# A change to a kernel

A Trainium2 kernel in raw Bass. Each change is traced through the code before it is run; then its result is given, and at the end why.

## The inputs

From the reference program:

~~~python
kernel_name = 'mk_dlrm_tower_d1_rec_r8_5defe3'
~~~

The reference program's inputs, by name, type and shape:

~~~text
r_bottom_output: float32 [512, 128]
ids: int32 [512, 26]
tbl_0: float32 [125000, 128]
tbl_1: float32 [12500, 128]
tbl_2: float32 [1000, 128]
tbl_3: float32 [12500, 128]
tbl_4: float32 [12500, 128]
tbl_5: float32 [1000, 128]
tbl_6: float32 [12500, 128]
tbl_7: float32 [12500, 128]
tbl_8: float32 [1250, 128]
tbl_9: float32 [1000, 128]
tbl_10: float32 [12500, 128]
tbl_11: float32 [1000, 128]
tbl_12: float32 [1250, 128]
tbl_13: float32 [1000, 128]
tbl_14: float32 [1250, 128]
tbl_15: float32 [12500, 128]
tbl_16: float32 [1250, 128]
tbl_17: float32 [12500, 128]
tbl_18: float32 [1000, 128]
tbl_19: float32 [1250, 128]
tbl_20: float32 [1000, 128]
tbl_21: float32 [1250, 128]
tbl_22: float32 [1000, 128]
tbl_23: float32 [1000, 128]
tbl_24: float32 [1250, 128]
tbl_25: float32 [1250, 128]
W_top1: float32 [479, 512]
b_top1: float32 [512]
W_top2: float32 [512, 256]
b_top2: float32 [256]
W_top3: float32 [256, 1]
~~~

## The kernel

This version passes the check below.

~~~python
from contextlib import ExitStack
import concourse.bass as bass
from concourse import mybir
FP32 = mybir.dt.float32
ALU = mybir.AluOpType
ACT = mybir.ActivationFunctionType
def dlrm_program(nc, bottom, ids, tables, W1, b1, W2, b2, W3, y_out):
    P = 128
    B, D = bottom.shape
    TABLES = len(tables)
    F = TABLES + 1
    TILES = B // P
    FS = 32
    GS = P // FS
    GROUPS = P // GS
    H1, H2 = W2.shape
    N1, N2 = H1 // P, H2 // P
    TU = 4
    xunits = [list(range(f, min(f + TU, F))) for f in range(0, F, TU)]
    NX = len(xunits)
    XA = [u for u in range(NX) if u % 2 == 0]
    XV = [u for u in range(NX) if u % 2 == 1]
    GB = 4
    GU = 2 * GB
    NG = GROUPS // GU
    CH = 3
    rows = [F - 1 - CH * m for m in range(F // CH)]
    first_row = [sum(rows[:m]) for m in range(len(rows))]
    KZ = sum(rows)
    ctx = ExitStack()
    with ctx:
        def sb(name, shape, dt=FP32):
            return ctx.enter_context(nc.sbuf_tensor(name, shape, dt))
        def pb(name, shape):
            return ctx.enter_context(nc.psum_tensor(name, shape, FP32))
        def sem(name):
            return ctx.enter_context(nc.semaphore(name))
        idx = sb("idx", [P, TILES, TABLES], mybir.dt.int32)
        feat = sb("feat", [P, TILES, F, D])
        featT = sb("featT", [D, B, FS])
        bottomT = sb("bottomT", [D, B])
        ident = sb("ident", [P, P])
        z = sb("z", [F, 2, F, P])
        zT = sb("zT", [P, 2, CH, P])
        w1z = sb("w1z", [P, CH, H1])
        w1b = sb("w1b", [D, H1])
        w2 = sb("w2", [P, N1, H2])
        w3 = sb("w3", [P, N2])
        b1c = sb("b1c", [P, N1])
        b2c = sb("b2c", [P, N2])
        h1 = sb("h1", [P, N1, P])
        h2 = sb("h2", [P, N2, P])
        y = sb("y", [1, B])
        psX = [pb(f"psX{i}", [P, TU, P]) for i in range(2)]
        psG = [pb(f"psG{i}", [P, 2, 512]) for i in range(2)]
        psL = [pb(f"psL{i}", [P, 4, P]) for i in range(2)]
        idx_in = sem("idx_in")
        bottom_in = sem("bottom_in")
        rows_in = [[sem(f"rows_in_{t}_{u}") for u in range(NX)] for t in range(TILES)]
        w1_zeroed = sem("w1_zeroed")
        weights_in = sem("weights_in")
        ident_zeroed = sem("ident_zeroed")
        ident_made = sem("ident_made")
        pads_zeroed = sem("pads_zeroed")
        xposed = sem("xposed")
        xcopied_a = sem("xcopied_a")
        xcopied_v = sem("xcopied_v")
        gram_done = sem("gram_done")
        zcopied_a = sem("zcopied_a")
        zcopied_v = sem("zcopied_v")
        packed = [sem(f"packed_{i}") for i in range(2)]
        l1_done = sem("l1_done")
        h1_a = sem("h1_a")
        h1_v = sem("h1_v")
        l2_done = sem("l2_done")
        h2_a = sem("h2_a")
        h2_v = sem("h2_v")
        l3_done = sem("l3_done")
        y_made = sem("y_made")
        y_out_done = sem("y_out_done")
        block = ctx.enter_context(nc.Block())
        PACKS = len(rows)
        def gram_block(n, s):
            v = psG[n % 2][FS * s:FS * s + F, :, 0:GB * GS * F]
            return v.rearrange("i k (g s j) -> i s j k g", g=GB, s=GS)[:, s]
        def z_block(t, n, s):
            b0 = GS * GU * (n % NG)
            v = z[:, t % 2, :, b0:b0 + GS * GU].rearrange("i j (k g s) -> i s j k g", k=2, s=GS)
            return v[:, s]
        @block.sync
        def _(sp):
            sp.dma_start(idx[:], ids.rearrange("(t p) f -> p t f", p=P)).then_inc(idx_in, 16)
            sp.dma_start(feat[:, :, 0, :], bottom.rearrange("(t p) d -> p t d", p=P)).then_inc(bottom_in, 16)
            sp.dma_start(w1b[:], W1[W1.shape[0] - D:, :]).then_inc(weights_in, 16)
            sp.dma_start(w2[:], W2.rearrange("(k p) n -> p k n", p=P)).then_inc(weights_in, 16)
            with nc.allow_non_contiguous_dma(reason="a bias or a weight column over partitions"):
                sp.dma_start(w3[:], W3.rearrange("(k p) o -> p (k o)", p=P)).then_inc(weights_in, 16)
                sp.dma_start(b1c[:], b1.rearrange("(k p) -> p k", p=P)).then_inc(weights_in, 16)
                sp.dma_start(b2c[:], b2.rearrange("(k p) -> p k", p=P)).then_inc(weights_in, 16)
            sp.wait_ge(w1_zeroed, 1)
            start = 0
            for i in range(F - 1):
                n = F - 1 - i
                p0 = first_row[i // CH] + rows[i // CH] - n
                sp.dma_start(w1z[p0:p0 + n, i % CH, :], W1[start:start + n, :]).then_inc(weights_in, 16)
                start += n
            for t in range(TILES):
                sp.wait_ge(zcopied_a, 2 * NG * (t + 1))
                sp.wait_ge(zcopied_v, 2 * NG * (t + 1))
                if t >= 2:
                    sp.wait_ge(l1_done, t - 1)
                for m in range(PACKS):
                    sp.dma_start(zT[first_row[m]:first_row[m] + rows[m], t % 2, :, :],
                                 z[CH * m + 1:F, t % 2, CH * m:CH * m + CH, :]).then_inc(packed[t % 2], 16)
            sp.wait_ge(y_made, TILES)
            sp.dma_start(y_out.rearrange("b o -> o b"), y[0:1, :]).then_inc(y_out_done, 16)
            sp.wait_ge(y_out_done, 16)
        @block.gpsimd
        def _(pool):
            nc.gpsimd.memset(ident[:], 0.0).then_inc(ident_zeroed, 1)
            pool.wait_ge(ident_zeroed, 1)
            nc.gpsimd.affine_select(out=ident[:], in_=ident[:], compare_op=ALU.not_equal, fill=1.0, base=0,
                                    pattern=[[-1, P]], channel_multiplier=1).then_inc(ident_made, 1)
            pool.wait_ge(idx_in, 16)
            for t in range(TILES):
                for u, unit in enumerate(xunits):
                    for f in unit:
                        if f:
                            nc.gpsimd.indirect_dma_start(
                                feat[:, t, f, :], None, tables[f - 1],
                                bass.IndirectOffsetOnAxis(idx[:, t, f - 1:f], 0)).then_inc(rows_in[t][u], 16)
        @block.tensor
        def _(pe):
            pe.wait_ge(ident_made, 1)
            pe.wait_ge(bottom_in, 16)
            for t in range(TILES):
                for u, unit in enumerate(xunits):
                    n = NX * t + u
                    pe.wait_ge(rows_in[t][u], 16 * sum(f > 0 for f in unit))
                    if n >= 2:
                        before = (n - 2) % NX
                        done, mine = (xcopied_a, XA) if before in XA else (xcopied_v, XV)
                        pe.wait_ge(done, len(mine) * ((n - 2) // NX) + mine.index(before) + 1)
                    for k, f in enumerate(unit):
                        last = nc.tensor.transpose(psX[n % 2][:, k, :], feat[:, t, f, :], ident[:])
                    last.then_inc(xposed, 1)
                pe.wait_ge(xcopied_a, len(XA) * (t + 1))
                pe.wait_ge(xcopied_v, len(XV) * (t + 1))
                if t == 0:
                    pe.wait_ge(pads_zeroed, 1)
                for v in range(NG):
                    n = NG * t + v
                    if n >= 2:
                        pe.wait_ge(zcopied_a, 2 * (n - 1))
                        pe.wait_ge(zcopied_v, 2 * (n - 1))
                    for g in range(GU):
                        out = psG[n % 2][:, g // GB, (g % GB) * GS * F:(g % GB + 1) * GS * F]
                        b0 = P * t + GS * (GU * v + g)
                        last = nc.tensor.matmul(out, featT[:, b0:b0 + GS, :].rearrange("d s f -> d (s f)"),
                                                featT[:, b0:b0 + GS, 0:F], start=True, stop=True)
                    last.then_inc(gram_done, 1)
                if t == 0:
                    pe.wait_ge(weights_in, 16 * (5 + F - 1))
                if t >= 1:
                    pe.wait_ge(h2_a, t)
                    pe.wait_ge(y_made, t)
                pe.wait_ge(packed[t % 2], 16 * PACKS * (t // 2 + 1))
                for o in range(N1):
                    for c in range(CH):
                        nc.tensor.matmul(psL[o // 2][:, o % 2, :], w1z[0:KZ, c, P * o:P * (o + 1)], zT[0:KZ, t % 2, c, :],
                                         start=(c == 0), stop=False)
                    last = nc.tensor.matmul(psL[o // 2][:, o % 2, :], w1b[:, P * o:P * (o + 1)],
                                            bottomT[:, P * t:P * (t + 1)], start=False, stop=True)
                last.then_inc(l1_done, 1)
                pe.wait_ge(h1_a, 2 * (t + 1))
                pe.wait_ge(h1_v, 2 * (t + 1))
                for o in range(N2):
                    for c in range(N1):
                        last = nc.tensor.matmul(psL[o][:, 2, :], w2[:, c, P * o:P * (o + 1)],
                                                h1[:, c, :], start=(c == 0), stop=(c == N1 - 1))
                last.then_inc(l2_done, 1)
                pe.wait_ge(h2_a, t + 1)
                pe.wait_ge(h2_v, t + 1)
                for c in range(N2):
                    last = nc.tensor.matmul(psL[1][0:1, 3, :], w3[:, c:c + 1], h2[:, c, :],
                                            start=(c == 0), stop=(c == N2 - 1))
                last.then_inc(l3_done, 1)
        def featT_slots(t, unit):
            return featT[:, P * t:P * (t + 1), unit[0]:unit[-1] + 1]
        @block.scalar
        def _(act):
            for t in range(TILES):
                for u in XA:
                    n = NX * t + u
                    act.wait_ge(xposed, n + 1)
                    k = len(xunits[u])
                    if u == 0:
                        nc.scalar.activation(bottomT[:, P * t:P * (t + 1)], psX[n % 2][:, 0, :], ACT.Copy)
                    nc.scalar.activation(featT_slots(t, xunits[u]),
                                         psX[n % 2][:, 0:k, :].rearrange("d f b -> d b f"),
                                         ACT.Copy).then_inc(xcopied_a, 1)
                for v in range(NG):
                    n = NG * t + v
                    act.wait_ge(gram_done, n + 1)
                    if v == 0 and t >= 2:
                        act.wait_ge(packed[t % 2], 16 * PACKS * (t // 2))
                    for s in (0, 1):
                        nc.scalar.activation(z_block(t, n, s), gram_block(n, s), ACT.Copy).then_inc(zcopied_a, 1)
                act.wait_ge(l1_done, t + 1)
                if t == 0:
                    act.wait_ge(weights_in, 16 * (5 + F - 1))
                for o in (0, 1):
                    nc.scalar.activation(h1[:, o, :], psL[o // 2][:, o % 2, :], ACT.Relu, bias=b1c[:, o:o + 1]).then_inc(h1_a, 1)
                act.wait_ge(l2_done, t + 1)
                nc.scalar.activation(h2[:, 0, :], psL[0][:, 2, :], ACT.Relu, bias=b2c[:, 0:1]).then_inc(h2_a, 1)
        @block.vector
        def _(dve):
            nc.vector.memset(w1z[:], 0.0).then_inc(w1_zeroed, 1)
            nc.vector.memset(featT[:, :, F:FS], 0.0).then_inc(pads_zeroed, 1)
            for t in range(TILES):
                for u in XV:
                    n = NX * t + u
                    dve.wait_ge(xposed, n + 1)
                    k = len(xunits[u])
                    nc.vector.tensor_copy(featT_slots(t, xunits[u]),
                                          psX[n % 2][:, 0:k, :].rearrange("d f b -> d b f")).then_inc(xcopied_v, 1)
                for v in range(NG):
                    n = NG * t + v
                    dve.wait_ge(gram_done, n + 1)
                    if v == 0 and t >= 2:
                        dve.wait_ge(packed[t % 2], 16 * PACKS * (t // 2))
                    for s in (2, 3):
                        nc.vector.tensor_copy(z_block(t, n, s), gram_block(n, s)).then_inc(zcopied_v, 1)
                dve.wait_ge(l1_done, t + 1)
                if t == 0:
                    dve.wait_ge(weights_in, 16 * (5 + F - 1))
                for o in (2, 3):
                    nc.vector.tensor_scalar(h1[:, o, :], psL[o // 2][:, o % 2, :], b1c[:, o:o + 1], 0.0,
                                            ALU.add, ALU.max).then_inc(h1_v, 1)
                dve.wait_ge(l2_done, t + 1)
                nc.vector.tensor_scalar(h2[:, 1, :], psL[1][:, 2, :], b2c[:, 1:2], 0.0,
                                        ALU.add, ALU.max).then_inc(h2_v, 1)
                dve.wait_ge(l3_done, t + 1)
                nc.vector.tensor_copy(y[0:1, P * t:P * (t + 1)], psL[1][0:1, 3, :]).then_inc(y_made, 1)
def kernel(**inputs):
    import numpy as _np
    import concourse.bacc as _bacc
    from concourse import mybir as _mybir
    from concourse.bass_utils import run_bass_kernel_spmd as _run
    nc = _bacc.Bacc("TRN2", target_bir_lowering=False, num_devices=1)
    table_names = [f"tbl_{i}" for i in range(26)]
    arrays, args = {}, {}
    for name in ["r_bottom_output", "ids", *table_names, "W_top1", "b_top1", "W_top2", "b_top2", "W_top3"]:
        a = _np.ascontiguousarray(inputs[name])
        arrays[f"in_{name}"] = a
        args[name] = nc.dram_tensor(f"in_{name}", a.shape, _mybir.dt.from_np(a.dtype), kind="ExternalInput").ap()
    y = nc.dram_tensor("out_y", (inputs["ids"].shape[0], 1), _mybir.dt.float32, kind="ExternalOutput").ap()
    dlrm_program(nc, args["r_bottom_output"], args["ids"], [args[n] for n in table_names], args["W_top1"],
                 args["b_top1"], args["W_top2"], args["b_top2"], args["W_top3"], y)
    r = _run(nc, [arrays], core_ids=[0])
    return r.results[0]["out_y"]
~~~

## The check

Each version is built for the chip and then run in the instruction-level simulator with its race detector on. The run must end, and the outputs must be finite and agree with the reference within bounds. A version can fail by a data race, a semaphore race, a deadlock, NaN or inf, wrong values, a read of memory that it has not written, or a refusal by the build. The simulator fills memory that was never written with NaN and refuses most reads of bytes that still belong to an earlier tile. The race detector takes semaphore waits and drains, with what follows from them, as order. Queue order serves between TensorE's matmuls and transposes, except in the row-tile case below; on another engine it does not order a compute instruction's write after an earlier compute instruction's read, whatever the distance. It also counts as data races, when nothing orders them, two engines on one PSUM bank and 32-partition quadrant, reads included; two matmuls from different row tiles of one tiling mode into one bank and quadrant; and two Pool instructions in which different Q7 cores both read or both write the same 16 partitions, the cores being counted from each operand's start partition. A wait on an engine's compute instruction covers its earlier compute instructions. Most reads of SBUF or PSUM bytes last written under another tensor's name are refused, padding included.

## Change 1, to the kernel above

~~~diff
--- before.py
+++ after.py
@@ -2,6 +2,8 @@
 import concourse.bass as bass
 from concourse import mybir
 FP32 = mybir.dt.float32
+FP32R = mybir.dt.float32r
+INT32 = mybir.dt.int32
 ALU = mybir.AluOpType
 ACT = mybir.ActivationFunctionType
 def dlrm_program(nc, bottom, ids, tables, W1, b1, W2, b2, W3, y_out):
@@ -15,18 +17,72 @@
     GROUPS = P // GS
     H1, H2 = W2.shape
     N1, N2 = H1 // P, H2 // P
+    NR = 8
+    small = [f for f in range(1, F) if tables[f - 1].shape[0] <= NR * P]
+    Q = tables[small[0] - 1].shape[0] // NR
+    assert all(tables[f - 1].shape[0] == NR * Q for f in small)
+    BY_ACT = [2 if j % 2 else 1 for j in range(len(small))]
+    slots = [1, 2, 3, 0] + list(range(4, F))
+    slot_of = {f: s for s, f in enumerate(slots)}
+    LATE = 3
+    gathered = [f for f in range(F) if f not in small]
+    xunits = [[0, 4, 5], [7, 8], [9, 11, 13], [15, 16, 17], [18, 20, 22], [25, 26], [1, 2]]
+    assert sorted(sum(xunits, [])) == gathered
+    NX = len(xunits)
     TU = 4
-    xunits = [list(range(f, min(f + TU, F))) for f in range(0, F, TU)]
-    NX = len(xunits)
-    XA = [u for u in range(NX) if u % 2 == 0]
-    XV = [u for u in range(NX) if u % 2 == 1]
+    order = [f for unit in xunits for f in unit]
+    place = {f: k for k, f in enumerate(order)}
     GB = 4
     GU = 2 * GB
     NG = GROUPS // GU
+    gunits = [(t, GU * v, GU, 0, F) for t in range(TILES - 1) for v in range(NG)]
+    gunits += [(TILES - 1, GU * v, GU, LATE, F) for v in range(NG)]
+    gunits += [(TILES - 1, 0, GROUPS, 0, LATE)]
     CH = 3
     rows = [F - 1 - CH * m for m in range(F // CH)]
     first_row = [sum(rows[:m]) for m in range(len(rows))]
     KZ = sum(rows)
+    PACKS = len(rows)
+    def w1_row(f, g):
+        return f * (F - 1) - f * (f - 1) // 2 + g - f - 1
+    def w1_pieces():
+        pieces = []
+        for i in range(F - 1):
+            p0 = first_row[i // CH] - (CH * (i // CH) + 1)
+            for j in range(i + 1, F):
+                r = w1_row(min(slots[i], slots[j]), max(slots[i], slots[j]))
+                last = pieces[-1] if pieces else None
+                if last and last[2] == i % CH and last[3] + last[1] == p0 + j and last[0] + last[1] == r:
+                    pieces[-1] = (last[0], last[1] + 1, last[2], last[3])
+                else:
+                    pieces.append((r, 1, i % CH, p0 + j))
+        return pieces
+    W1P = w1_pieces()
+    WEIGHTS = 5 + len(W1P)
+    plan = [("ids", 0), ("ids", 1)]
+    for j in range(len(small)):
+        plan.append(("small", j))
+        if j + 2 < len(small):
+            plan.append(("ids", j + 2))
+        if j >= 4:
+            plan += [("xpose", 0, u) for u in range(2 * (j - 4), min(2 * (j - 3), NX))]
+    plan += [("gram", 0)] + [("xpose", 1, u) for u in range(NX)] + [("layers", 0)]
+    for t in range(1, TILES - 1):
+        plan += [("gram", t)]
+        if t + 1 < TILES - 1:
+            plan += [("xpose", t + 1, u) for u in range(NX)]
+        plan += [("layers", t)]
+    last = TILES - 1
+    plan = [x for x in plan if x != ("layers", last - 1)]
+    plan += [("xpose", last, u) for u in range(NX - 1)] + [("gram", last), ("layers", last - 1),
+             ("xpose", last, NX - 1), ("gram late", last), ("layers", last)]
+    xsteps = [x for x in plan if x[0] in ("ids", "small", "xpose")]
+    def copier(x):
+        return "dve" if x[0] == "xpose" and x[2] % 2 else "act"
+    def copies_by(engine, x):
+        return sum(copier(y) == engine for y in xsteps[:xsteps.index(x) + 1])
+    def fills(x):
+        return sum(y[0] != "small" for y in xsteps[:xsteps.index(x) + 1])
     ctx = ExitStack()
     with ctx:
         def sb(name, shape, dt=FP32):
@@ -35,11 +91,22 @@
             return ctx.enter_context(nc.psum_tensor(name, shape, FP32))
         def sem(name):
             return ctx.enter_context(nc.semaphore(name))
-        idx = sb("idx", [P, TILES, TABLES], mybir.dt.int32)
-        feat = sb("feat", [P, TILES, F, D])
+        idx = sb("idx", [P, TILES, TABLES], INT32)
+        ids_r = sb("ids_r", [P, TILES, TABLES], FP32R)
+        ident = sb("ident", [P, P])
+        ident_r = sb("ident_r", [P, P], FP32R)
+        row_int = sb("row_int", [P, NR], INT32)
+        row = sb("row", [P, NR])
+        minus_row = sb("minus_row", [P, NR])
+        feat = sb("feat", [P, 2, len(order), D])
+        whole = sb("whole", [Q, 2, NR, D])
+        hi = sb("hi", [Q, 2, NR, D], FP32R)
+        lo = sb("lo", [Q, 2, NR, D], FP32R)
+        ids_all = sb("ids_all", [P, 2, B])
+        distance = sb("distance", [P, B])
+        onehot = sb("onehot", [P, NR, B], FP32R)
         featT = sb("featT", [D, B, FS])
         bottomT = sb("bottomT", [D, B])
-        ident = sb("ident", [P, P])
         z = sb("z", [F, 2, F, P])
         zT = sb("zT", [P, 2, CH, P])
         w1z = sb("w1z", [P, CH, H1])
@@ -55,14 +122,24 @@
         psG = [pb(f"psG{i}", [P, 2, 512]) for i in range(2)]
         psL = [pb(f"psL{i}", [P, 4, P]) for i in range(2)]
         idx_in = sem("idx_in")
-        bottom_in = sem("bottom_in")
+        bottom_in = [sem(f"bottom_in_{i}") for i in range(2)]
         rows_in = [[sem(f"rows_in_{t}_{u}") for u in range(NX)] for t in range(TILES)]
+        whole_in = [sem(f"whole_in_{i}") for i in range(2)]
         w1_zeroed = sem("w1_zeroed")
         weights_in = sem("weights_in")
         ident_zeroed = sem("ident_zeroed")
         ident_made = sem("ident_made")
+        row_numbered = sem("row_numbered")
+        row_made = sem("row_made")
+        ids_r_made = sem("ids_r_made")
         pads_zeroed = sem("pads_zeroed")
-        xposed = sem("xposed")
+        hi_made = sem("hi_made")
+        lo_made = sem("lo_made")
+        distance_made = sem("distance_made")
+        onehot_a = sem("onehot_a")
+        onehot_v = sem("onehot_v")
+        onehot_used = sem("onehot_used")
+        xfilled = sem("xfilled")
         xcopied_a = sem("xcopied_a")
         xcopied_v = sem("xcopied_v")
         gram_done = sem("gram_done")
@@ -78,99 +155,164 @@
         l3_done = sem("l3_done")
         y_made = sem("y_made")
         y_out_done = sem("y_out_done")
+        xcopied = {"act": xcopied_a, "dve": xcopied_v}
         block = ctx.enter_context(nc.Block())
-        PACKS = len(rows)
         def gram_block(n, s):
-            v = psG[n % 2][FS * s:FS * s + F, :, 0:GB * GS * F]
-            return v.rearrange("i k (g s j) -> i s j k g", g=GB, s=GS)[:, s]
-        def z_block(t, n, s):
-            b0 = GS * GU * (n % NG)
-            v = z[:, t % 2, :, b0:b0 + GS * GU].rearrange("i j (k g s) -> i s j k g", k=2, s=GS)
-            return v[:, s]
+            _, _, products, j0, j1 = gunits[n]
+            part = psG[n % 2][FS * s:FS * s + F]
+            if products == GU:
+                v = part[:, :, 0:GB * GS * (j1 - j0)]
+                return v.rearrange("i k (g s j) -> i s j k g", g=GB, s=GS)[:, s]
+            v = part[:, 0, 0:products * GS * (j1 - j0)]
+            return v.rearrange("i (g s j) -> i s j g", g=products, s=GS)[:, s]
+        def z_block(n, s):
+            t, g0, products, j0, j1 = gunits[n]
+            v = z[:, t % 2, j0:j1, GS * g0:GS * (g0 + products)]
+            if products == GU:
+                return v.rearrange("i j (k g s) -> i s j k g", k=2, s=GS)[:, s]
+            return v.rearrange("i j (g s) -> i s j g", s=GS)[:, s]
+        def units_of(t, late):
+            return [n for n, g in enumerate(gunits) if g[0] == t and (g[2] != GU) == late]
+        def featT_slots(t, unit):
+            s = [slot_of[f] for f in unit]
+            step = s[1] - s[0]
+            assert s == list(range(s[0], s[-1] + 1, step))
+            return featT[:, P * t:P * (t + 1), s[0]:s[-1] + 1:step]
         @block.sync
         def _(sp):
+            def load_whole(j):
+                if j >= 2:
+                    sp.wait_ge(lo_made, j - 1)
+                sp.dma_start(whole[:, j % 2], tables[small[j] - 1].rearrange("(q r) d -> q r d", r=NR)
+                             ).then_inc(whole_in[j % 2], 16)
+            def load_bottom(t):
+                if t >= 2:
+                    sp.wait_ge(xfilled, fills(("xpose", t - 2, 0)))
+                sp.dma_start(feat[:, t % 2, place[0]], bottom[P * t:P * (t + 1), :]).then_inc(bottom_in[t % 2], 16)
             sp.dma_start(idx[:], ids.rearrange("(t p) f -> p t f", p=P)).then_inc(idx_in, 16)
-            sp.dma_start(feat[:, :, 0, :], bottom.rearrange("(t p) d -> p t d", p=P)).then_inc(bottom_in, 16)
+            load_whole(0)
+            load_whole(1)
+            load_bottom(0)
+            load_bottom(1)
+            sp.wait_ge(w1_zeroed, 1)
+            share = -(-len(W1P) // (len(small) - 2))
+            for j in range(2, len(small)):
+                load_whole(j)
+                for r, n, c, p in W1P[share * (j - 2):share * (j - 1)]:
+                    sp.dma_start(w1z[p:p + n, c, :], W1[r:r + n, :]).then_inc(weights_in, 16)
             sp.dma_start(w1b[:], W1[W1.shape[0] - D:, :]).then_inc(weights_in, 16)
             sp.dma_start(w2[:], W2.rearrange("(k p) n -> p k n", p=P)).then_inc(weights_in, 16)
             with nc.allow_non_contiguous_dma(reason="a bias or a weight column over partitions"):
                 sp.dma_start(w3[:], W3.rearrange("(k p) o -> p (k o)", p=P)).then_inc(weights_in, 16)
                 sp.dma_start(b1c[:], b1.rearrange("(k p) -> p k", p=P)).then_inc(weights_in, 16)
                 sp.dma_start(b2c[:], b2.rearrange("(k p) -> p k", p=P)).then_inc(weights_in, 16)
-            sp.wait_ge(w1_zeroed, 1)
-            start = 0
-            for i in range(F - 1):
-                n = F - 1 - i
-                p0 = first_row[i // CH] + rows[i // CH] - n
-                sp.dma_start(w1z[p0:p0 + n, i % CH, :], W1[start:start + n, :]).then_inc(weights_in, 16)
-                start += n
+            def pack(t, m):
+                sp.dma_start(zT[first_row[m]:first_row[m] + rows[m], t % 2, :, :],
+                             z[CH * m + 1:F, t % 2, CH * m:CH * m + CH, :]).then_inc(packed[t % 2], 16)
             for t in range(TILES):
-                sp.wait_ge(zcopied_a, 2 * NG * (t + 1))
-                sp.wait_ge(zcopied_v, 2 * NG * (t + 1))
+                if t + 2 < TILES:
+                    load_bottom(t + 2)
+                sp.wait_ge(zcopied_a, 2 * (units_of(t, False)[-1] + 1))
+                sp.wait_ge(zcopied_v, 2 * (units_of(t, False)[-1] + 1))
                 if t >= 2:
                     sp.wait_ge(l1_done, t - 1)
                 for m in range(PACKS):
-                    sp.dma_start(zT[first_row[m]:first_row[m] + rows[m], t % 2, :, :],
-                                 z[CH * m + 1:F, t % 2, CH * m:CH * m + CH, :]).then_inc(packed[t % 2], 16)
+                    if (t, m) != (TILES - 1, 0):
+                        pack(t, m)
+            sp.wait_ge(zcopied_a, 2 * len(gunits))
+            sp.wait_ge(zcopied_v, 2 * len(gunits))
+            pack(TILES - 1, 0)
             sp.wait_ge(y_made, TILES)
             sp.dma_start(y_out.rearrange("b o -> o b"), y[0:1, :]).then_inc(y_out_done, 16)
             sp.wait_ge(y_out_done, 16)
         @block.gpsimd
         def _(pool):
             nc.gpsimd.memset(ident[:], 0.0).then_inc(ident_zeroed, 1)
+            nc.gpsimd.iota(row_int[:], pattern=[[1, NR]], base=0, channel_multiplier=NR).then_inc(row_numbered, 1)
             pool.wait_ge(ident_zeroed, 1)
             nc.gpsimd.affine_select(out=ident[:], in_=ident[:], compare_op=ALU.not_equal, fill=1.0, base=0,
                                     pattern=[[-1, P]], channel_multiplier=1).then_inc(ident_made, 1)
             pool.wait_ge(idx_in, 16)
             for t in range(TILES):
                 for u, unit in enumerate(xunits):
+                    if t >= 2:
+                        pool.wait_ge(xfilled, fills(("xpose", t - 2, u)))
                     for f in unit:
                         if f:
                             nc.gpsimd.indirect_dma_start(
-                                feat[:, t, f, :], None, tables[f - 1],
+                                feat[:, t % 2, place[f], :], None, tables[f - 1],
                                 bass.IndirectOffsetOnAxis(idx[:, t, f - 1:f], 0)).then_inc(rows_in[t][u], 16)
         @block.tensor
         def _(pe):
-            pe.wait_ge(ident_made, 1)
-            pe.wait_ge(bottom_in, 16)
-            for t in range(TILES):
-                for u, unit in enumerate(xunits):
-                    n = NX * t + u
-                    pe.wait_ge(rows_in[t][u], 16 * sum(f > 0 for f in unit))
-                    if n >= 2:
-                        before = (n - 2) % NX
-                        done, mine = (xcopied_a, XA) if before in XA else (xcopied_v, XV)
-                        pe.wait_ge(done, len(mine) * ((n - 2) // NX) + mine.index(before) + 1)
-                    for k, f in enumerate(unit):
-                        last = nc.tensor.transpose(psX[n % 2][:, k, :], feat[:, t, f, :], ident[:])
-                    last.then_inc(xposed, 1)
-                pe.wait_ge(xcopied_a, len(XA) * (t + 1))
-                pe.wait_ge(xcopied_v, len(XV) * (t + 1))
+            def x_free(n):
+                if n >= 2:
+                    before = xsteps[n - 2]
+                    pe.wait_ge(xcopied[copier(before)], copies_by(copier(before), before))
+            def spread_ids(n, j):
+                x_free(n)
+                for t in range(TILES):
+                    last = nc.tensor.matmul(psX[n % 2][:, t, :],
+                                            ids_r[:, t, small[j] - 1:small[j]].to_broadcast([P, P]),
+                                            ident_r[:], start=True, stop=True)
+                last.then_inc(xfilled, 1)
+            def look_up(n, j):
+                x_free(n)
+                pe.wait_ge(hi_made, j + 1)
+                pe.wait_ge(lo_made, j + 1)
+                by_dve = NR - BY_ACT[j]
+                for r in range(NR):
+                    if r < by_dve:
+                        pe.wait_ge(onehot_v, NR * j - sum(BY_ACT[:j]) + r + 1)
+                    else:
+                        pe.wait_ge(onehot_a, sum(BY_ACT[:j]) + r - by_dve + 1)
+                    nc.tensor.matmul(psX[n % 2][:].rearrange("d t b -> d (t b)"), hi[:, j % 2, r, :],
+                                     onehot[0:Q, r, :], start=(r == 0), stop=False)
+                    last = nc.tensor.matmul(psX[n % 2][:].rearrange("d t b -> d (t b)"), lo[:, j % 2, r, :],
+                                            onehot[0:Q, r, :], start=False, stop=(r == NR - 1))
+                    last.then_inc(onehot_used, 1)
+            def transpose(n, t, u):
+                x_free(n)
+                if u == 0:
+                    pe.wait_ge(bottom_in[t % 2], 16 * (t // 2 + 1))
+                pe.wait_ge(rows_in[t][u], 16 * sum(f > 0 for f in xunits[u]))
+                for k, f in enumerate(xunits[u]):
+                    last = nc.tensor.transpose(psX[n % 2][:, k, :], feat[:, t % 2, place[f], :], ident[:])
+                last.then_inc(xfilled, 1)
+            def gram(t, late):
+                newest = ("xpose", t, NX - 2 if t == TILES - 1 and not late else NX - 1)
+                pe.wait_ge(xcopied_a, copies_by("act", newest))
+                pe.wait_ge(xcopied_v, copies_by("dve", newest))
                 if t == 0:
-                    pe.wait_ge(pads_zeroed, 1)
-                for v in range(NG):
-                    n = NG * t + v
+                    pe.wait_ge(pads_zeroed, 2)
+                for n in units_of(t, late):
+                    _, g0, products, j0, j1 = gunits[n]
                     if n >= 2:
                         pe.wait_ge(zcopied_a, 2 * (n - 1))
                         pe.wait_ge(zcopied_v, 2 * (n - 1))
-                    for g in range(GU):
-                        out = psG[n % 2][:, g // GB, (g % GB) * GS * F:(g % GB + 1) * GS * F]
-                        b0 = P * t + GS * (GU * v + g)
+                    w = GS * (j1 - j0)
+                    for g in range(products):
+                        if products == GU:
+                            out = psG[n % 2][:, g // GB, (g % GB) * w:(g % GB + 1) * w]
+                        else:
+                            out = psG[n % 2][:, 0, g * w:(g + 1) * w]
+                        b0 = P * t + GS * (g0 + g)
                         last = nc.tensor.matmul(out, featT[:, b0:b0 + GS, :].rearrange("d s f -> d (s f)"),
-                                                featT[:, b0:b0 + GS, 0:F], start=True, stop=True)
+                                                featT[:, b0:b0 + GS, j0:j1], start=True, stop=True)
                     last.then_inc(gram_done, 1)
+            def layers(t):
                 if t == 0:
-                    pe.wait_ge(weights_in, 16 * (5 + F - 1))
+                    pe.wait_ge(weights_in, 16 * WEIGHTS)
                 if t >= 1:
                     pe.wait_ge(h2_a, t)
                     pe.wait_ge(y_made, t)
                 pe.wait_ge(packed[t % 2], 16 * PACKS * (t // 2 + 1))
                 for o in range(N1):
+                    out = psL[o // 2][:, o % 2, :]
                     for c in range(CH):
-                        nc.tensor.matmul(psL[o // 2][:, o % 2, :], w1z[0:KZ, c, P * o:P * (o + 1)], zT[0:KZ, t % 2, c, :],
+                        nc.tensor.matmul(out, w1z[0:KZ, c, P * o:P * (o + 1)], zT[0:KZ, t % 2, c, :],
                                          start=(c == 0), stop=False)
-                    last = nc.tensor.matmul(psL[o // 2][:, o % 2, :], w1b[:, P * o:P * (o + 1)],
-                                            bottomT[:, P * t:P * (t + 1)], start=False, stop=True)
+                    last = nc.tensor.matmul(out, w1b[:, P * o:P * (o + 1)], bottomT[:, P * t:P * (t + 1)],
+                                            start=False, stop=True)
                 last.then_inc(l1_done, 1)
                 pe.wait_ge(h1_a, 2 * (t + 1))
                 pe.wait_ge(h1_v, 2 * (t + 1))
@@ -185,63 +327,156 @@
                     last = nc.tensor.matmul(psL[1][0:1, 3, :], w3[:, c:c + 1], h2[:, c, :],
                                             start=(c == 0), stop=(c == N2 - 1))
                 last.then_inc(l3_done, 1)
-        def featT_slots(t, unit):
-            return featT[:, P * t:P * (t + 1), unit[0]:unit[-1] + 1]
+            pe.wait_ge(ident_made, 1)
+            pe.wait_ge(ids_r_made, 2)
+            for kind, *at in plan:
+                if kind == "ids":
+                    spread_ids(xsteps.index((kind, *at)), *at)
+                elif kind == "small":
+                    look_up(xsteps.index((kind, *at)), *at)
+                elif kind == "xpose":
+                    transpose(xsteps.index((kind, *at)), *at)
+                elif kind == "layers":
+                    layers(*at)
+                else:
+                    gram(*at, kind == "gram late")
+        def copy_rows(eng_copy, t, u):
+            k = len(xunits[u])
+            n = xsteps.index(("xpose", t, u))
+            return eng_copy(featT_slots(t, xunits[u]), psX[n % 2][:, 0:k, :].rearrange("d f b -> d b f"))
         @block.scalar
         def _(act):
-            for t in range(TILES):
-                for u in XA:
-                    n = NX * t + u
-                    act.wait_ge(xposed, n + 1)
-                    k = len(xunits[u])
-                    if u == 0:
-                        nc.scalar.activation(bottomT[:, P * t:P * (t + 1)], psX[n % 2][:, 0, :], ACT.Copy)
-                    nc.scalar.activation(featT_slots(t, xunits[u]),
-                                         psX[n % 2][:, 0:k, :].rearrange("d f b -> d b f"),
-                                         ACT.Copy).then_inc(xcopied_a, 1)
-                for v in range(NG):
-                    n = NG * t + v
+            def split_high(j):
+                act.wait_ge(whole_in[j % 2], 16 * (j // 2 + 1))
+                if j >= 2:
+                    act.wait_ge(onehot_used, NR * (j - 1))
+                nc.scalar.activation(hi[:, j % 2], whole[:, j % 2], ACT.Copy).then_inc(hi_made, 1)
+            def copy_ids(j):
+                if j >= 2:
+                    act.wait_ge(onehot_v, NR * (j - 1) - sum(BY_ACT[:j - 1]))
+                    act.wait_ge(distance_made, sum(BY_ACT[:j - 1]))
+                n = xsteps.index(("ids", j))
+                act.wait_ge(xfilled, fills(("ids", j)))
+                nc.scalar.activation(ids_all[:, j % 2], psX[n % 2][:].rearrange("p t b -> p (t b)"),
+                                     ACT.Copy).then_inc(xcopied_a, 1)
+            def make_onehot(j):
+                act.wait_ge(xcopied_a, copies_by("act", ("ids", j)))
+                for i in range(BY_ACT[j]):
+                    r = NR - BY_ACT[j] + i
+                    made = sum(BY_ACT[:j]) + i
+                    if made:
+                        act.wait_ge(onehot_a, made)
+                    nc.scalar.activation(distance[:], ids_all[:, j % 2], ACT.Abs,
+                                         bias=minus_row[:, r:r + 1]).then_inc(distance_made, 1)
+                    act.wait_ge(distance_made, made + 1)
+                    if j >= 1:
+                        act.wait_ge(onehot_used, NR * (j - 1) + r + 1)
+                    nc.scalar.activation(onehot[:, r, :], distance[:], ACT.Relu, bias=1.0,
+                                         scale=-1.0).then_inc(onehot_a, 1)
+            def copy_looked_up(j):
+                n = xsteps.index(("small", j))
+                act.wait_ge(onehot_used, NR * (j + 1))
+                nc.scalar.activation(featT[:, :, slot_of[small[j]]], psX[n % 2][:].rearrange("d t b -> d (t b)"),
+                                     ACT.Copy).then_inc(xcopied_a, 1)
+            def copy_transposed(t, u):
+                n = xsteps.index(("xpose", t, u))
+                act.wait_ge(xfilled, fills(("xpose", t, u)))
+                if u == 0:
+                    nc.scalar.activation(bottomT[:, P * t:P * (t + 1)], psX[n % 2][:, 0, :], ACT.Copy)
+                copy_rows(lambda out, in_: nc.scalar.activation(out, in_, ACT.Copy), t, u).then_inc(xcopied_a, 1)
+            def copy_gram(t, late):
+                if t >= 2 and not late:
+                    act.wait_ge(packed[t % 2], 16 * PACKS * (t // 2))
+                for n in units_of(t, late):
                     act.wait_ge(gram_done, n + 1)
-                    if v == 0 and t >= 2:
-                        act.wait_ge(packed[t % 2], 16 * PACKS * (t // 2))
                     for s in (0, 1):
-                        nc.scalar.activation(z_block(t, n, s), gram_block(n, s), ACT.Copy).then_inc(zcopied_a, 1)
+                        nc.scalar.activation(z_block(n, s), gram_block(n, s), ACT.Copy).then_inc(zcopied_a, 1)
+            def layers(t):
+                if t == 0:
+                    act.wait_ge(weights_in, 16 * WEIGHTS)
                 act.wait_ge(l1_done, t + 1)
-                if t == 0:
-                    act.wait_ge(weights_in, 16 * (5 + F - 1))
                 for o in (0, 1):
-                    nc.scalar.activation(h1[:, o, :], psL[o // 2][:, o % 2, :], ACT.Relu, bias=b1c[:, o:o + 1]).then_inc(h1_a, 1)
+                    nc.scalar.activation(h1[:, o, :], psL[0][:, o, :], ACT.Relu, bias=b1c[:, o:o + 1]).then_inc(h1_a, 1)
                 act.wait_ge(l2_done, t + 1)
                 nc.scalar.activation(h2[:, 0, :], psL[0][:, 2, :], ACT.Relu, bias=b2c[:, 0:1]).then_inc(h2_a, 1)
+            split_high(0)
+            act.wait_ge(row_made, 2)
+            for kind, *at in plan:
+                if kind == "ids":
+                    copy_ids(*at)
+                elif kind == "small":
+                    make_onehot(*at)
+                    if at[0] + 1 < len(small):
+                        split_high(at[0] + 1)
+                    copy_looked_up(*at)
+                elif kind == "xpose":
+                    if copier((kind, *at)) == "act":
+                        copy_transposed(*at)
+                elif kind == "layers":
+                    layers(*at)
+                else:
+                    copy_gram(*at, kind == "gram late")
         @block.vector
         def _(dve):
-            nc.vector.memset(w1z[:], 0.0).then_inc(w1_zeroed, 1)
-            nc.vector.memset(featT[:, :, F:FS], 0.0).then_inc(pads_zeroed, 1)
-            for t in range(TILES):
-                for u in XV:
-                    n = NX * t + u
-                    dve.wait_ge(xposed, n + 1)
-                    k = len(xunits[u])
-                    nc.vector.tensor_copy(featT_slots(t, xunits[u]),
-                                          psX[n % 2][:, 0:k, :].rearrange("d f b -> d b f")).then_inc(xcopied_v, 1)
-                for v in range(NG):
-                    n = NG * t + v
+            def split_low(j):
+                dve.wait_ge(hi_made, j + 1)
+                if j >= 2:
+                    dve.wait_ge(onehot_used, NR * (j - 1))
+                nc.vector.tensor_tensor(lo[:, j % 2], whole[:, j % 2], hi[:, j % 2], ALU.subtract).then_inc(lo_made, 1)
+            def make_onehot(j):
+                dve.wait_ge(xcopied_a, copies_by("act", ("ids", j)))
+                for r in range(NR - BY_ACT[j]):
+                    if j >= 1:
+                        dve.wait_ge(onehot_used, NR * (j - 1) + r + 1)
+                    nc.vector.tensor_scalar(onehot[:, r, :], ids_all[:, j % 2], row[:, r:r + 1], None,
+                                            ALU.is_equal).then_inc(onehot_v, 1)
+            def copy_transposed(t, u):
+                dve.wait_ge(xfilled, fills(("xpose", t, u)))
+                copy_rows(nc.vector.tensor_copy, t, u).then_inc(xcopied_v, 1)
+            def copy_gram(t, late):
+                if t >= 2 and not late:
+                    dve.wait_ge(packed[t % 2], 16 * PACKS * (t // 2))
+                for n in units_of(t, late):
                     dve.wait_ge(gram_done, n + 1)
-                    if v == 0 and t >= 2:
-                        dve.wait_ge(packed[t % 2], 16 * PACKS * (t // 2))
                     for s in (2, 3):
-                        nc.vector.tensor_copy(z_block(t, n, s), gram_block(n, s)).then_inc(zcopied_v, 1)
+                        nc.vector.tensor_copy(z_block(n, s), gram_block(n, s)).then_inc(zcopied_v, 1)
+            def layers(t):
+                if t == 0:
+                    dve.wait_ge(weights_in, 16 * WEIGHTS)
                 dve.wait_ge(l1_done, t + 1)
-                if t == 0:
-                    dve.wait_ge(weights_in, 16 * (5 + F - 1))
                 for o in (2, 3):
-                    nc.vector.tensor_scalar(h1[:, o, :], psL[o // 2][:, o % 2, :], b1c[:, o:o + 1], 0.0,
+                    nc.vector.tensor_scalar(h1[:, o, :], psL[1][:, o - 2, :], b1c[:, o:o + 1], 0.0,
                                             ALU.add, ALU.max).then_inc(h1_v, 1)
                 dve.wait_ge(l2_done, t + 1)
                 nc.vector.tensor_scalar(h2[:, 1, :], psL[1][:, 2, :], b2c[:, 1:2], 0.0,
                                         ALU.add, ALU.max).then_inc(h2_v, 1)
                 dve.wait_ge(l3_done, t + 1)
                 nc.vector.tensor_copy(y[0:1, P * t:P * (t + 1)], psL[1][0:1, 3, :]).then_inc(y_made, 1)
+            nc.vector.memset(w1z[:], 0.0).then_inc(w1_zeroed, 1)
+            dve.wait_ge(row_numbered, 1)
+            nc.vector.tensor_copy(row[:], row_int[:]).then_inc(row_made, 1)
+            dve.wait_ge(row_made, 1)
+            nc.vector.tensor_scalar(minus_row[:], row[:], -1.0, None, ALU.mult).then_inc(row_made, 1)
+            dve.wait_ge(ident_made, 1)
+            nc.vector.tensor_copy(ident_r[:], ident[:]).then_inc(ids_r_made, 1)
+            dve.wait_ge(idx_in, 16)
+            nc.vector.tensor_copy(ids_r[:], idx[:]).then_inc(ids_r_made, 1)
+            split_low(0)
+            for kind, *at in plan:
+                if kind == "small":
+                    make_onehot(*at)
+                    if at[0] + 1 < len(small):
+                        split_low(at[0] + 1)
+                    if at[0] == 0:
+                        nc.vector.memset(featT[:, :, F:FS], 0.0).then_inc(pads_zeroed, 1)
+                        nc.vector.memset(featT[:, P * (TILES - 1):B, 0:len(xunits[-1])], 0.0).then_inc(pads_zeroed, 1)
+                elif kind == "xpose":
+                    if copier((kind, *at)) == "dve":
+                        copy_transposed(*at)
+                elif kind == "layers":
+                    layers(*at)
+                elif kind in ("gram", "gram late"):
+                    copy_gram(*at, kind == "gram late")
 def kernel(**inputs):
     import numpy as _np
     import concourse.bacc as _bacc
~~~

### Trace

1. The diff, hunk by hunk.
- Constants: `small`, `slots`, seven `xunits`, `gunits`, `w1_pieces`, one `plan`, and counters `copies_by` and `fills`.
- SBUF: `feat` shrinks to two slots of 18 features. New are `ids_r`, `ident_r`, `row*`, `whole`, `hi`, `lo`, `ids_all`, `distance`, `onehot`.
- Semaphores: `bottom_in` and `whole_in` per slot, `xfilled` for `xposed`, plus hi/lo/distance/onehot counters.
- Views: `gram_block`, `z_block`, `featT_slots` by unit.
- Sync: table loads, W1 pieces, a late pack. Pool: `iota`, two-slot gathers.
- TensorE: id broadcast, one-hot lookup, transposes, grams, layers by plan. ScalarE and VectorE follow the same plan.

2. Shapes. F = 27. `psX` viewed as `d (t b)` against B fixes B = 512, TILES = 4, D = 128. The assert on `xunits` leaves `small` = 3, 6, 10, 12, 14, 19, 21, 23, 24, nine tables. Slots: feature 1 at 0, 2 at 1, 3 at 2, 0 at 3, the others at their own number. Units give slots 3-5, 7-8, 9/11/13, 15-17, 18/20/22, 25-26 and 0-1, each of one step, so the assert in `featT_slots` holds.

3. Space. Large tensors with H1 = 512, H2 = 256: featT 65536, z 27648, feat 18432, onehot 16384, whole/hi/lo 24576, and the rest near 30 KB, about 183 KB per partition against roughly 208 KiB usable. PSUM stays at 2 + 4 + 2 = 8 banks.

4. Are the W1 rows right after the slot permutation? KZ = 26+23+...+2 = 126. For i = 0, j = 1, p0 = 0 - 1, so partition 0, the row where `pack` puts z[1, :, 0]. The W1 row is taken from the sorted feature pair. The mapping is consistent.

5. Lookup arithmetic. `iota` gives NR*p + r, and `"(q r) d -> q r d"` puts table row q*NR + r at partition q, slice r. ScalarE forms relu(1 - |id - row|), VectorE `is_equal`; both are one-hot. `hi` plus `lo` restores the row. Ids below 1024 survive the broadcast through `ident_r`. PSUM accumulation opens with r = 0 `start=True` and never reopens, so the flags are sound.

6. Buffer reuse in the lookup. For j = 2, `load_whole` waits `lo_made` 1, and that subtract waited `hi_made` 1, so both readers of `whole[0]` are finished. `split_high(2)` waits `onehot_used` 8, the end of lookup 0. `copy_ids(2)` waits `onehot_v` 7 and `distance_made` 1, all readers of `ids_all[0]`. `onehot` r for j = 1 waits 8*0 + r + 1. `distance` is guarded by `onehot_a` and `distance_made`. No cyclic wait: ScalarE makes onehot j before it waits for lookup j to be used.

7. Plan by hand. It opens ids0, ids1, small0, ids2, small1, ids3, and so on. Transposes enter from j = 4: j=4 gives u 0,1; j=5 gives 2,3; j=6 gives 4,5; j=7 gives `range(6, min(8, 7))`, u 6. For j = 8 it is `range(8, min(10, 7))`, empty. The tail is therefore small7, xpose(0,6), small8, gram(0).

8. Does gram(0) wait for everything it reads? Its waits are:
`newest = ("xpose", t, NX - 2 if t == TILES - 1 and not late else NX - 1)`
`pe.wait_ge(xcopied_a, copies_by("act", newest))`
For t = 0, `newest` is xpose(0,6). `copies_by("act", newest)` counts 9 ids + small 0..7 (8) + transposes u 0,2,4,6 (4) = 21. The copy of small8 is number 22. The wait is satisfied with 21, without it.

9. Is the copy of small8 ordered otherwise? `copy_looked_up(8)` waits `onehot_used` 72, an increment on the last matmul of lookup 8, then writes `featT[:, :, slot_of[24]]`, all 512 columns. TensorE goes straight on to gram(0): the `xcopied_v` wait counts u 1,3,5, three; `pads_zeroed` 2 comes after VectorE's small0 work, long past. The unit n = 0 has no `zcopied` wait, nor n = 1. The small8 lookup's own `x_free` waits only for the step two earlier, which is small7. Nothing joins copy 22 to the first gram.

10. The access: `featT[:, b0:b0 + GS, :]` as stationary takes all 32 slots, and `j0:j1` = 0:27 as moving takes slot 24. ScalarE writes slot 24 for the same columns. TensorE reads and ScalarE writes the same SBUF bytes with no order between them. Both are released by the same matmul, and ScalarE, at about 0.83 ns per element by the Trainium skill on ScalarE, needs over 400 ns for 512 columns, so the overlap is practically certain. Slot 24 had no earlier writer: neither memset covers it. The first gram may thus also read unwritten bytes.

11. Could a count elsewhere hide this? Gram 2's and 3's waits include copy 22, since later transposes follow it in `xsteps`; gram(1) too. The gap belongs to gram(0) alone.

12. Remaining places. Last tile, early gram: slots 0,1 are zeroed by the second memset, and only rows i >= 4 of columns j >= 3 are packed, so the zeros are not used. The late unit has w = 12, 32*12 = 384 columns in one bank, n = 16, and waits zcopied 30, unit 14. Its copy fills columns 0..2, and `pack(3, 0)` waits 34 on both counters. The packed count on slot 1 is 16*9*2. ScalarE takes quadrants 0,1 and VectorE 2,3.

13. Weighing. The unordered read against write of `featT` slot 24 in gram(0) is there on every schedule. NaN from the unwritten slot would be a consequence of the same missing wait, and could be reported first; the race is the more direct failure. Forecast: a data race between ScalarE's copy for small table 8 and the first gram matmuls.

Verdict before the run: it fails with a data race (chance of passing: 4 in 100).

### Result

The version read memory that it had not written, or went out of bounds.

~~~text
RuntimeError: Attempt to read data for sbuf tensor featT (id: 20) accessed memory that's partially uninitialized
~~~

## Trying a fix

Steps 8 to 10 found it: `gram(0)` waits for 21 ScalarE copies, while the copy of feature 24 is number 22. The message gives `featT` (id: 20) as partially uninitialized, which fits that copy's slot 24. The wait must reach `("small", 8)`.

~~~diff
--- before.py
+++ after.py
@@ -281,4 +281,6 @@
             def gram(t, late):
                 newest = ("xpose", t, NX - 2 if t == TILES - 1 and not late else NX - 1)
+                if t == 0:
+                    newest = ("small", len(small) - 1)
                 pe.wait_ge(xcopied_a, copies_by("act", newest))
                 pe.wait_ge(xcopied_v, copies_by("dve", newest))
~~~

For t = 0 the waits become 22 on `xcopied_a` and 3 on `xcopied_v`, so every slot of the first tile is written before the first gram. ScalarE makes copy 22 before its own `copy_gram(0)`, so no cycle of waits arises. Later grams already count past 22. The remaining risk is a second fault in the late unit or the packing that the early stop hid; their counts recount as sound. Chance of passing: 88 in 100.

The patched version passed the check.

The pass confirms that the missing wait was the fault, and the check found no second one; the patched version was not run on a chip. The patch cures it: `xcopied_a` must now reach 22 before the first gram, while `xcopied_v` stays at 3. It gives up only the start of units 0 and 1 ahead of that copy. `gram(1)` already waits for 26 ScalarE copies, so no other gram needs mending.

## Why change 1 failed

The rule that decides the case: a consumer's waits, with what follows from them, must order it after every write by another engine whose bytes it needs. It rests on the Trainium skill's page "Trainium Architecture — The Big Picture", by which engines run in parallel and synchronize only through semaphores. Before the change, `len(XA) * (t + 1)` and `len(XV) * (t + 1)` counted every copy of the tile. A chip could be harmed too, since the gram could use old SBUF bytes in slot 24 for some of the samples 0 to 63 (inferred, not run).

The trace in hindsight. Steps 8 to 10 reached the cause; step 13 ranked it wrongly. It called the race "the more direct failure" and allowed that NaN "could be reported first", but still forecast the race. Step 10 had already written "Slot 24 had no earlier writer". A missing wait before the first write of a slot lets the reader arrive at unwritten bytes, and the copy cannot begin before the last lookup matmul ends. That made an uninitialized read the better forecast, on the printed code alone.

Step 11 is right that the gap belongs to `gram(0)` alone, and it can be narrowed: only units 0 and 1 are exposed, because units 2 and 3 wait on `zcopied_a`, which ScalarE raises after copy 22. Step 10 also says both sides are "released by the same matmul"; only ScalarE waits on its increment, while TensorE proceeds in program order. The deciding counts of steps 7 and 8 hold.

To carry over. When a plan interleaves several producers of one buffer, check for each producing engine that the consumer is ordered, by its own wait or by what follows from another, after the last producer it needs in plan order, not only the last of one kind. If the missed write is the first to those bytes, an uninitialized read may well be reported before a race.
